# A change to a kernel

A Trainium2 kernel in raw Bass. Each change is traced through the code before it is run; then its result is given, and at the end why.

## The inputs

The reference program's inputs, by name, type and shape:

~~~text
x: float32 [625, 768]
src: int32 [20000]
dst: int32 [20000]
L0_gnn_W1s: float32 [768, 768]
L0_gnn_b1s: float32 [768]
L0_gnn_W1d: float32 [768, 768]
L0_gnn_b1d: float32 [768]
L0_gnn_attn1: float32 [8, 96]
L0_gnn_ln1_w: float32 [768]
L0_gnn_ln1_b: float32 [768]
L0_gnn_Wos: float32 [768, 768]
L0_gnn_bos: float32 [768]
L0_gnn_Wod: float32 [768, 768]
L0_gnn_bod: float32 [768]
L0_gnn_attno: float32 [1, 768]
L0_gnn_lno_w: float32 [768]
L0_gnn_lno_b: float32 [768]
L0_ffn_gate_w: float32 [768, 16]
L0_ffn_gate_b: float32 [16]
L0_ffn_fc1_w: float32 [16, 768, 1536]
L0_ffn_fc1_b: float32 [16, 1536]
L0_ffn_ln_w: float32 [16, 1536]
L0_ffn_ln_b: float32 [16, 1536]
L0_ffn_fc2_w: float32 [16, 1536, 768]
L0_ffn_fc2_b: float32 [16, 768]
~~~

## The kernel

This version passes the check below. Parts that the changes do not touch are left out, as marked.

~~~python
import concourse.bass as bass
from concourse import mybir
from contextlib import ExitStack, contextmanager
F32 = mybir.dt.float32
F16 = mybir.dt.float16
F32R = mybir.dt.float32r
I32 = mybir.dt.int32
ALU = mybir.AluOpType
ACT = mybir.ActivationFunctionType
AX = mybir.AxisListType
N, D, E_GNN = 625, 768, 20000
P, T = 125, 5
COLS = E_GNN // P
GROUPS = T * T
EB = 128
NQ, NQI = 256, 192
KD = D // 128
HALF = D // 2
SLOPE, EPS = 0.2, 1e-5
ABSENT = -1e30
G = 8
OCTETS = -(-((E_GNN + GROUPS * (EB - 1)) // EB) // G)
MIN_OCTETS = -(-(-(-E_GNN // EB)) // G)
INFLIGHT = 5
FOUR, BUFS = 4, 4
APART = ((0, 112), (112, P))
BESIDE, EVERY = 5, 5
LAST_COLUMN = (GROUPS - 1) * P + (GROUPS - 1) // 4 * 12
X, FF = 16, 1536
TOP = 3
KF = FF // 128
S = 128
SHARED = (N + S - 1) // S
MAXT = SHARED + (N * TOP + X * (S - 1)) // S
MINT = SHARED + (N * TOP + S - 1) // S
NTAB = MAXT + 1
@contextmanager
def stage(nc):
    used = []
    def sem(name):
        used.append(nc.alloc_semaphore(name))
        return used[-1]
    with ExitStack() as memory:
        yield memory, sem
        nc.clear_and_free_semaphores(used)
        nc.all_engine_barrier()
class Chain:
    def __init__(self, engine, sem):
        self.engine, self.sem, self.n = engine, sem, 0
    def __call__(self, ins):
        self.n += 1
        ins.then_inc(self.sem, 1)
        self.engine.wait_ge(self.sem, self.n)
def gnn_moe(nc, a, out):
    top = ExitStack()
    with top:
        def sb(name, shape, dt=F32, ctx=top):
            return ctx.enter_context(nc.sbuf_tensor(name, shape, dt))
        def dram(name, shape, dt=F32):
            return nc.dram_tensor(name, shape, dt, kind="Internal").ap()
        psum = top.enter_context(nc.psum_tensor("psum", [128, 8 * 512], F32))
# ... lines 62 to 66 left out
        before = sb("before", [P, P])
# ... lines 68 to 74 left out
def row_stats(nc, chain, src, width, stats, mv):
    parts = width // (384 if width == D else 512)
    step = width // parts
    for c in range(parts):
        last = nc.vector.bn_stats(stats[:, c, :], src[:, c * step:(c + 1) * step])
        if c < parts - 1:
            last.then_inc(chain.sem, 1)
            chain.n += 1
    chain(last)
    chain(nc.vector.bn_aggr(mv, stats[:, 0:parts, :].rearrange("p c s -> p (c s)")))
def graph_layers(nc, a, gnn, sb, dram, psum, bank, x_rows, ident, eps, before, ones):
    def gb(name, shape, dt=F32):
        return sb(name, shape, dt, gnn)
# ... lines 88 to 105 left out
    def inputs(k):
        p = ("W1s", "W1d", "b1s", "b1d", "attn1", "ln1_w", "ln1_b") if k == 0 else \
            ("Wos", "Wod", "bos", "bod", "attno", "lno_w", "lno_b")
        return [a["L0_gnn_" + n] for n in p]
# ... lines 110 to 112 left out
    def node_tiles(pe, q):
        word = pe.value_load(tile_words[0:1, bass.ds(q, 1)], min_val=0, max_val=36 * (64 ** 4 - 1) // 63)
        return [[((word >> (6 * u + 3 * side)) & 7).with_bounds(min_val=0, max_val=T - 1) for side in range(2)]
                for u in range(4)]
    def last_octet_of(eng):
        return eng.value_load(last_octet[0:1, 0:1], min_val=(MIN_OCTETS - 1) | 1, max_val=(OCTETS - 1) | 1)
# ... lines 119 to 122 left out
    for k in range(2):
        H = heads[k]
        HD = D // H
# ... lines 126 to 189 left out
        lin_row = sb(f"lin_row{k}", [128, H, N], F32, kept)
# ... lines 191 to 195 left out
        with stage(nc) as (project, sem):
# ... lines 197 to 218 left out
            def product(n):
                t, c = divmod(n, 2)
                return fs[:, t, :] if c == 0 else fd[:, t % 2, :]
            def half_bank(m):
                return bank[7] if k == 0 else bank[m % 4]
            ROOM = 1 if k == 0 else 4
            TAB_SET = 32 * (T + 1)
            def octets_after(m):
                return range(m * OCTETS // (2 * T), (m + 1) * OCTETS // (2 * T))
            def early_bank(m):
                return bank[(2, 3, 6, 7)[m % 4]]
# ... lines 230 to 304 left out
                def source_product(m):
                    t, h = divmod(m, 2)
                    pe.wait_ge(xT_ok, 2 * T)
                    pe.wait_ge(w_in[0], 16)
                    if m >= 4:
                        pe.wait_ge(early_copied, m - 3)
                    for kk in range(KD):
                        last = nc.tensor.matmul(early_bank(m)[0:P, 0:HALF], xT[:, kk, t * P:(t + 1) * P],
                                                weights[:, 0, kk, h * HALF:(h + 1) * HALF],
                                                start=(kk == 0), stop=(kk == KD - 1))
                    last.then_inc(early_ok, 1)
# ... lines 316 to 338 left out
            def order_act(act):
# ... lines 340 to 356 left out
                for n in range(2 * T):
                    act.wait_ge(turned, n + 1)
                    t, h = divmod(n, 2)
                    nc.scalar.copy(xT[:, 3 * h:3 * h + 3, t * P:(t + 1) * P],
                                   bank[6 + n % 2][:, 0:3 * P].rearrange("p (k n) -> p k n", k=3)).then_inc(xT_ok, 1)
                def copy_source(m):
                    t, h = divmod(m, 2)
                    act.wait_ge(early_ok, m + 1)
                    nc.scalar.copy(fs[0:P, t, h * HALF:(h + 1) * HALF], early_bank(m)[0:P, 0:HALF]).then_inc(early_copied, 1)
                for m in range(BESIDE - 1):
                    copy_source(m)
# ... lines 368 to 370 left out
                for i in range(COLS // FOUR):
# ... lines 372 to 376 left out
                    nc.scalar.activation(to_item[:, i % BUFS, 1, :], away_item[:, i % 2, :], ACT.Relu,
                                         scale=-1.0, bias=1.0).then_inc(item_hot_act, 1)
                    if i % EVERY == 1 and BESIDE - 1 + i // EVERY < 2 * T:
                        copy_source(BESIDE - 1 + i // EVERY)
                act.wait_ge(permuted, COLS // FOUR)
                for e in range(2):
                    nc.scalar.copy(col[:, e, 0:NQI], bank[e][:, 0:NQI]).then_inc(col_ok, 1)
                for e in range(2):
                    nc.scalar.copy(col16[:, e, :], bank[e][:, 0:NQI]).then_inc(col_ok, 1)
                act.wait_ge(row_turned, 1)
                nc.scalar.copy(row16[:].rearrange("q b e -> q (b e)"), bank[2][:]).then_inc(row_ok, 1)
            def order_dve(dve):
                link = Chain(dve, o_chain)
# ... lines 390 to 520 left out
                def tile_word():
                    link(nc.vector.scalar_tensor_tensor(out=item_tile[0:1, 0, :], in0=item_tile[0:1, 1, :], scalar=8.0,
                                                        in1=item_tile[0:1, 0, :], op0=ALU.mult, op1=ALU.add))
                    by_quad = item_tile[0:1, 0, :].rearrange("o (g u) -> o g u", u=4)
                    link(nc.vector.tensor_copy(words_f[:], by_quad[:, :, 0]))
                    for u in range(1, 4):
                        link(nc.vector.scalar_tensor_tensor(out=words_f[:], in0=by_quad[:, :, u], scalar=float(64 ** u),
                                                            in1=words_f[:], op0=ALU.mult, op1=ALU.add))
                    link(nc.vector.tensor_copy(tile_words[:], words_f[:]))
# ... lines 530 to 545 left out
            def hots(dve, o):
                if o >= 2:
                    dve.wait_ge(counted, o - 1)
                for e in range(2):
                    four = [EB, G // FOUR, P, FOUR]
                    last = nc.vector.tensor_tensor(hot[:, o % 2, e], iota_n.unsqueeze(1).to_broadcast(four),
                                                   col16[:, e, o * G:(o + 1) * G].rearrange("e (w u) -> e w u", u=FOUR)
                                                   .unsqueeze(2).to_broadcast(four), ALU.is_equal)
                last.then_inc(hot_ok, 1)
            def count(pe, o):
                words = [pe.value_load(column_words[0:1, 4 * o + v:4 * o + v + 1], min_val=0,
                                       max_val=LAST_COLUMN * 4097) for v in range(4)]
                pe.wait_ge(hot_ok, o + 1)
                for u in range(G):
                    word = words[u // 2]
                    at = ((word >> 12) if u % 2 else (word & 4095)).with_bounds(min_val=0, max_val=LAST_COLUMN)
                    last = nc.tensor.matmul(psum[0:P, bass.ds(at, P)], hot[:, o % 2, 1, u // FOUR, :, u % FOUR],
                                            hot[:, o % 2, 0, u // FOUR, :, u % FOUR],
                                            start=False, stop=False, skip_group_check=True)
                last.then_inc(counted, 1)
            with nc.Block() as block:
# ... lines 567 to 587 left out
                    def _(pool):
                        order_pool(pool)
                @block.scalar
                def _(act):
# ... lines 592 to 596 left out
                    if k == 1:
                        for n in range(2 * T):
                            act.wait_ge(turned, n + 1)
                            t, h = divmod(n, 2)
                            nc.scalar.copy(xT[:, 3 * h:3 * h + 3, t * P:(t + 1) * P],
                                           bank[4 + n % 4][:, 0:3 * P].rearrange("p (k n) -> p k n", k=3)
                                           ).then_inc(xT_ok, 1)
                    else:
                        act.wait_ge(tab_set, TAB_SET)
                    for n in range(2 * T):
                        t, c = divmod(n, 2)
                        if k == 1:
                            act.wait_ge(proj_read, 2 * (n + 1))
                        elif c == 0:
                            act.wait_ge(fs_ok, t + 1)
                        else:
                            act.wait_ge(proj_read, 2 * (t + 1))
                        nc.scalar.copy(parts[c][0][:, t, :], product(n)).then_inc(hi_ok, 1)
                    if k == 0:
                        act.wait_ge(counted, OCTETS)
                        for b in range(4):
                            nc.scalar.copy(flat[0:P, b * 500:(b + 1) * 500], bank[b][0:P, 0:500]).then_inc(copied, 1)
                        act.wait_ge(copied, 4)
                @block.tensor
                def _(pe):
                    if k == 0:
                        order_pe(pe)
                    for n in range(2 * T) if k == 1 else ():
                        t, h = divmod(n, 2)
                        if n >= 4:
                            pe.wait_ge(xT_ok, n - 3)
# ... lines 628 to 639 left out
                    for n in range(2 * T) if k == 1 else range(1, 2 * T, 2):
                        t, c = divmod(n, 2)
                        pe.wait_ge(xT_ok, 2 * t + 2)
                        pe.wait_ge(w_in[c], 16)
# ... lines 644 to 656 left out
                def _(dve):
# ... lines 658 to 668 left out
                    def low_part(n):
                        t, c = divmod(n, 2)
                        dve.wait_ge(hi_ok, n + 1)
                        nc.vector.tensor_tensor(parts[c][1][:, t, :], product(n), parts[c][0][:, t, :].bitcast(F32),
                                                ALU.subtract).then_inc(lo_ok, 1)
                    def linear_part(t):
                        link(nc.vector.tensor_tensor(prod[:], fs[:, t, :], attn_s[0:P, 0, :], ALU.mult))
                        nc.vector.tensor_reduce(lin[:, t, :], prod[:].rearrange("p (h d) -> p h d", h=H),
                                                AX.X, ALU.add).then_inc(lin_ok, 1)
                    for n in range(2 * T):
                        t, c = divmod(n, 2)
                        if k == 0 and c == 0:
                            dve.wait_ge(early_copied, 2 * t + 2)
                            nc.vector.tensor_tensor(fs[0:P, t, :], fs[0:P, t, :], vecs[0:P, 0, :], ALU.add).then_inc(fs_ok, 1)
# ... lines 683 to 688 left out
                        for h in range(2):
                            m = 2 * n + h if k == 1 else 2 * t + h
                            dve.wait_ge(proj_ok, m + 1)
                            if c == 1 and t >= 2 and h == 0:
                                dve.wait_ge(lo_ok, n - 3)
                                dve.wait_ge(hi_ok, n - 3)
                            nc.vector.tensor_tensor(product(n)[:, h * HALF:(h + 1) * HALF], half_bank(m)[0:P, 0:HALF],
                                                    vecs[0:P, c, h * HALF:(h + 1) * HALF], ALU.add).then_inc(proj_read, 1)
                            if h == 0 and n:
                                low_part(n - 1)
                            if h == 1 and c == 0:
                                dve.wait_ge(proj_read, m + 1)
                                if t:
# ... lines 702 to 708 left out
                    if k == 0:
                        dve.wait_ge(counted, OCTETS)
                        for b in range(4, 7):
                            width = min(500, T * N - b * 500)
                            link(nc.vector.tensor_copy(flat[0:P, b * 500:b * 500 + width], bank[b][0:P, 0:width]))
        with stage(nc) as (attend, sem):
            edges = ExitStack()
            pick = sb(f"pick{k}", [P, 4, 2, 2 * EB], F32R, edges)
            away = sb(f"away{k}", [P, 2, 4 * EB], F32, edges)
            rows = sb(f"rows{k}", [128, 4, 4 * EB], F16, edges)
            relu = sb(f"relu{k}", [EB, 4, 2 * D], F32, edges)
            logit = sb(f"logit{k}", [EB, G, H], F32, edges)
            idx = sb(f"idx{k}", [EB, G], I32, edges)
            row_in = [sem(f"row_in{k}{i}") for i in range(2)]
            go_act = sem(f"go_act{k}")
            (go, away_ok, pick_ok, z_ok, z_used, logit_ok, idx_ok) = (
                sem(f"{s}{k}") for s in ("go", "away_ok", "pick_ok", "z_ok", "z_used", "logit_ok", "idx_ok"))
            scattered = [sem(f"scattered{k}{u}") for u in range(G)]
            landed, lin_in = sem(f"landed{k}"), sem(f"lin_in{k}")
            A_PAIR = 1 if H > 1 else 2
            BY_ACT = 4 if H > 1 else 0
            if BY_ACT:
                act_sums = sem("act_sums")
            def edges_sp(sp):
                last = last_octet_of(sp)
                sp.sem_inc(landed, 1)
                for u in range(G):
                    sp.wait_ge(scattered[u], 16)
                    sp.sem_inc(landed, 1)
                for lo, hi in APART:
                    sp.dma_start(lin_row[lo:hi].rearrange("p h s -> p (h s)"),
                                 lin_tab[k].rearrange("h s -> (h s)").partition_broadcast(hi - lo)).then_inc(lin_in, 16)
                with sp.Fori(1, last + 1) as g:
                    for u in range(G):
                        sp.wait_ge(scattered[u], (g + 1) * 16)
                        sp.sem_inc(landed, 1)
                sp.wait_ge(lin_in, 32)
                sp.wait_ge(go_act, 2)
            def edges_pool(pool):
                def indices(half, g, again):
                    if again:
                        pool.wait_ge(landed, g * G + half * 4 - 3)
                    nc.gpsimd.tensor_copy(idx[:, half * 4:half * 4 + 4],
                                          slot_row[:, bass.ds(g * G + half * 4, 4)]).then_inc(idx_ok, 1)
                def scatter(u, g, done):
                    n = g * G + u
                    pool.wait_ge(idx_ok, g * 2 + u // 4 + 1)
                    if H > 1:
                        pool.wait_ge(logit_ok, g * 4 + u // 2 + 1)
                        if u % 2:
                            pool.wait_ge(act_sums, (g * 4 + u // 2 + 1) * BY_ACT)
                    else:
                        pool.wait_ge(z_used, n + 1)
                    pool.wait_ge(landed, done)
                    nc.gpsimd.sem_inc(go, 1)
                    nc.gpsimd.indirect_dma_start(
                        logit_tab[k], bass.IndirectOffsetOnAxis(ap=idx[:, u:u + 1], axis=0),
                        logit[:, u, :], None).then_inc(scattered[u], 16)
                last = last_octet_of(pool)
                indices(0, 0, False)
                indices(1, 0, False)
                for u in range(G):
                    scatter(u, 0, pool.value_load(landed_by[0:1, u:u + 1], min_val=1, max_val=G + 1))
                    if u == 6:
                        indices(0, 1, True)
                with pool.Fori(1, last + 1) as g:
                    word = pool.value_load(landed_words[0:1, bass.ds(g, 1)], min_val=0, max_val=8 ** G - 1)
                    for u in range(G):
                        since = ((word >> (3 * u)) & 7).with_bounds(min_val=0, max_val=7)
                        scatter(u, g, since + (g * G + u - 4))
                        if u == 2:
                            indices(1, g, True)
                        if u == 6:
                            indices(0, g + 1, True)
                pool.wait_ge(landed, last * G + G + 1)
                pool.sem_inc(go, 1)
            def edges_pe(pe):
                def sums(i, j, tiles, again):
                    pe.wait_ge(pick_ok, j + 1)
                    if again:
                        pe.wait_ge(z_used, (j - 1) * A_PAIR)
                    for v in range(2):
                        to = 3 * (i % 2) * 512 + v * D
                        for lo, hi in (((0, 512), (512, D)) if v == 0 else ((0, 256), (256, D))):
                            for side in range(2):
                                for half in range(2):
                                    last = nc.tensor.matmul(
                                        psum[0:EB, to + lo:to + hi], pick[:, i, v, side * EB:(side + 1) * EB],
                                        parts[side][half][:, bass.ds(tiles[2 * (i % 2) + v][side], 1), lo:hi]
                                        .rearrange("p o d -> p (o d)"),
                                        start=(side == 0 and half == 0), stop=(side == 1 and half == 1))
                    last.then_inc(z_ok, 1)
                last = last_octet_of(pe)
                def octet(g, again):
                    for i in range(4):
                        if i % 2 == 0:
                            tiles = node_tiles(pe, g * 2 + i // 2)
                        sums(i, g * 4 + i, tiles, again or i >= 2)
                octet(0, False)
                octet(1, True)
                with pe.Fori(1, (last >> 1) + 1) as h:
                    octet((h * 2).with_bounds(min_val=2, max_val=NQI // G - 2), True)
                    octet((h * 2 + 1).with_bounds(min_val=3, max_val=NQI // G - 1), True)
            def edges_act(act):
                def load_rows(i, j):
                    act.dma_start(rows[:, i:i + 2, :].rearrange("p i e -> p (i e)"),
                                  row_tab[bass.ds(j * 2, 4), :].rearrange("v e -> (v e)")
                                  .partition_broadcast(128)).then_inc(row_in[i // 2], 16)
                def late_sums(i, j):
                    act.wait_ge(logit_ok, j + 1)
                    for c in range(BY_ACT):
                        h = H - BY_ACT + c
                        at = D + h * HD
                        nc.scalar.activation(relu[:, i, at:at + HD], relu[:, i, at:at + HD], ACT.Copy,
                                             accum_out=logit[:, 2 * i + 1, h:h + 1]).then_inc(act_sums, 1)
                def picks(i, j, g, again):
                    act.wait_ge(row_in[i // 2], (g + 1) * 16)
                    nc.scalar.activation(away[:, i % 2, :], rows[0:P, i, :], ACT.Abs,
                                         bias=minus_node[:]).then_inc(away_ok, 1)
                    act.wait_ge(away_ok, j + 1)
                    if i % 2:
                        load_rows(i - 1, j + 3)
                    if again:
                        act.wait_ge(z_ok, j - 3)
                    nc.scalar.activation(pick[:, i].rearrange("p v e -> p (v e)"), away[:, i % 2, :], ACT.Relu,
                                         scale=-1.0, bias=1.0).then_inc(pick_ok, 1)
# ... lines 835 to 847 left out
                for i in range(2):
                    act.wait_ge(row_in[i], last * 16 + 32)
                    act.sem_inc(go_act, 1)
            def edges_dve(dve):
                def weigh(i, j, again):
                    dve.wait_ge(z_ok, j + 1)
                    if again:
                        dve.wait_ge(logit_ok, j - 3)
                        dve.wait_ge(act_sums, (j - 3) * BY_ACT)
                    nc.vector.scalar_tensor_tensor(
                        out=relu[:, i, :].rearrange("p (v d) -> p v d", v=2),
                        in0=psum[0:EB, 3 * (i % 2) * 512:3 * (i % 2) * 512 + 2 * D].rearrange("p (v d) -> p v d", v=2),
                        scalar=0.0, in1=attn_s[:, 1:2, :].to_broadcast([128, 2, D]),
                        op0=ALU.max, op1=ALU.mult).then_inc(z_used, 1)
                def head_sums(i, j, again):
                    dve.wait_ge(z_used, j + 1)
                    if again:
                        dve.wait_ge(landed, 2 * (j - 3) + 1)
                    here = 2 * H - BY_ACT
                    nc.vector.tensor_reduce(logit[:, 2 * i:2 * i + 2, :].rearrange("p v h -> p (v h)")[:, 0:here],
                                            relu[:, i, 0:here * HD].rearrange("p (h d) -> p h d", h=here),
                                            AX.X, ALU.add).then_inc(logit_ok, 1)
                def dots(i, j, again):
                    dve.wait_ge(z_ok, j + 1)
                    if again:
                        dve.wait_ge(z_used, 2 * (j - 3))
                    for v in range(2):
                        if again:
                            dve.wait_ge(landed, 2 * (j - 4) + v + 2)
                        at = 3 * (i % 2) * 512 + v * D
                        last = nc.vector.scalar_tensor_tensor(
                            out=relu[:, i, v * D:(v + 1) * D], in0=psum[0:EB, at:at + D], scalar=0.0,
                            in1=attn_s[:, 1, :], op0=ALU.max, op1=ALU.mult, accum_out=logit[:, 2 * i + v, :])
                        last.then_inc(z_used, 1)
# ... lines 882 to 887 left out
                    with dve.Fori(1, last + 1) as g:
                        for i in range(4):
                            weigh(i, g * 4 + i, True)
                            head_sums((i + 3) % 4, g * 4 + i - 1, True)
                    head_sums(3, last * 4 + 3, True)
                else:
                    for i in range(4):
                        dots(i, i, False)
                    with dve.Fori(1, last + 1) as g:
                        for i in range(4):
                            dots(i, g * 4 + i, True)
            edges.close()
            layer.close()
            HEADS, RING = T * H, max(2 * H, 4)
            LEAD, AHEAD = (4, 3) if H > 1 else (2, 1)
            pair = sb(f"pair{k}", [P, 2, N, H], F32, attend)
            prob = sb(f"prob{k}", [P, RING, N], F32, attend)
            probT = sb(f"probT{k}", [P, 2, T, P], F32, attend)
            least = sb(f"least{k}", [P, RING], F32, attend)
            den = sb(f"den{k}", [P, RING], F32, attend)
            rden = sb(f"rden{k}", [P, H], F32, attend)
            o = sb(f"o{k}", [P, 2, D], F32, attend)
            o_neg = sb(f"o_neg{k}", [P, 2, D], F32, attend)
            pair_in = [sem(f"pair_in{k}{u}") for u in range(2)]
            x_in_again, shifted, normed = sem(f"x_in_again{k}"), sem(f"shifted{k}"), sem(f"normed{k}")
            if k == 1:
                x_and_b = sb("x_and_b", [P, T, D], F32, attend)
            (sum_ok, exp_ok, prob_ok, turned, probT_ok, summed, achain, neg_ok, elu_ok, std_ok, mul_ok, var_ok,
             added, o_used) = (
                sem(f"{s}{k}") for s in ("sum_ok", "exp_ok", "prob_ok", "p_turned", "probT_ok", "summed", "achain",
                                         "neg_ok", "elu_ok", "std_ok", "mul_ok", "a_var_ok", "added", "o_used"))
            def attend_sp(sp):
                tab = logit_tab[k][0:N * N, :].rearrange("(t p s) h -> t p (s h)", t=T, p=P)
                for t in range(T):
                    if t >= 2:
                        sp.wait_ge(sum_ok, (t - 1) * H)
                    if t == 1:
                        sp.wait_ge(pair_in[0], 32)
                    for lo, hi in APART:
                        sp.dma_start(pair[lo:hi, t % 2].rearrange("p s h -> p (s h)"),
                                     tab[t, lo:hi, :]).then_inc(pair_in[t % 2], 16)
                if k == 1:
                    for lo, hi in APART:
                        sp.dma_start(x_and_b[lo:hi], a["x"].rearrange("(t p) d -> p t d", p=P)[lo:hi]
                                     ).then_inc(x_in_again, 16)
            def attend_pool(pool):
                for t in range(T):
                    pool.wait_ge(mul_ok, 2 * t + 2)
                    if t >= 2:
                        pool.wait_ge(o_used, t - 1)
                    nc.gpsimd.tensor_scalar(o_neg[:, t % 2, :], o[:, t % 2, :], 0.0, None, ALU.min).then_inc(neg_ok, 1)
                    if k == 0:
                        pool.wait_ge(elu_ok, t + 1)
                        nc.gpsimd.tensor_tensor(x_rows[:, t, :], x_rows[:, t, :], o_neg[:, t % 2, :],
                                                ALU.add).then_inc(added, 1)
            def attend_pe(pe):
                def turn(n):
                    b = 4 + 2 * (n % 2)
                    pe.wait_ge(prob_ok, n + 1)
                    if n >= 2:
                        pe.wait_ge(probT_ok, 2 * (n - 1))
                    for c in range(T):
                        to = bank[b][0:P, c * P:(c + 1) * P] if c < 4 else bank[b + 1][0:P, 0:P]
                        last = nc.tensor.transpose(to, prob[:, n % RING, c * P:(c + 1) * P], ident[0:P, 0:P])
                    last.then_inc(turned, 1)
                def weighted_sum(n):
                    t, h = divmod(n, H)
                    pe.wait_ge(probT_ok, 2 * (n + 1))
                    if t >= 2 and h == 0:
                        pe.wait_ge(mul_ok, 2 * (t - 1))
                    for lo, w in ([(h * HD, HD)] if H > 1 else [(0, HALF), (HALF, HALF)]):
                        for c in range(T):
                            last = nc.tensor.matmul(
                                bank[2 * (t % 2) + lo // HALF][0:P, lo % HALF:lo % HALF + w],
                                probT[:, n % 2, c, :], fs[:, c, lo:lo + w], start=(c == 0), stop=(c == T - 1))
                    last.then_inc(summed, 1)
                turn(0)
                for n in range(HEADS):
                    if n + 1 < HEADS:
                        turn(n + 1)
                    weighted_sum(n)
            def attend_act(act):
                def exps(n):
                    act.wait_ge(sum_ok, n + 1)
                    nc.scalar.activation(prob[:, n % RING, :], prob[:, n % RING, :], ACT.Exp, scale=-1.0,
                                         bias=least[:, n % RING:n % RING + 1]).then_inc(exp_ok, 1)
                def copy_turned(n):
                    act.wait_ge(turned, n + 1)
                    if n >= 2:
                        act.wait_ge(summed, n - 1)
                    b = 4 + 2 * (n % 2)
                    nc.scalar.copy(probT[:, n % 2, 0:4, :].rearrange("p c q -> p (c q)"),
                                   bank[b][0:P, 0:4 * P]).then_inc(probT_ok, 1)
                    nc.scalar.copy(probT[:, n % 2, 4, :], bank[b + 1][0:P, 0:P]).then_inc(probT_ok, 1)
                def elu(t):
                    act.wait_ge(neg_ok, t + 1)
                    nc.scalar.activation(o_neg[:, t % 2, :], o_neg[:, t % 2, :], ACT.Exp).then_inc(elu_ok, 1)
                for n in range(AHEAD):
                    exps(n)
                for n in range(HEADS):
                    t, h = divmod(n, H)
                    if n + AHEAD < HEADS:
                        exps(n + AHEAD)
                    copy_turned(n)
                    if H > 1 and t and h == 5:
                        elu(t - 1)
                    if H == 1 and t >= 2:
                        elu(t - 2)
                for t in range(T - 1 if H > 1 else T - 2, T):
                    elu(t)
                act.wait_ge(var_ok, 1)
                nc.scalar.activation(std[:], mv[:, :, 1], ACT.Sqrt, bias=eps[0:P, :]).then_inc(std_ok, 1)
            def attend_dve(dve):
                link = Chain(dve, achain)
                def sums(n):
                    t, h = divmod(n, H)
                    if h == 0:
                        dve.wait_ge(pair_in[t % 2], 32 * (t // 2 + 1))
                    if n >= RING:
                        dve.wait_ge(turned, n - RING + 1)
                    nc.vector.tensor_tensor_reduce(prob[:, n % RING, :], pair[:, t % 2, :, h], lin_row[0:P, h, :],
                                                   1.0, -2 * ABSENT, ALU.add, ALU.min,
                                                   least[:, n % RING:n % RING + 1]).then_inc(sum_ok, 1)
                def weigh(n):
                    dve.wait_ge(exp_ok, n + 1)
                    nc.vector.tensor_tensor_reduce(prob[:, n % RING, :], prob[:, n % RING, :], counts[0:P, n // H, :],
                                                   1.0, 0.0, ALU.mult, ALU.add,
                                                   den[:, n % RING:n % RING + 1]).then_inc(prob_ok, 1)
                def scale(t):
                    dve.wait_ge(prob_ok, (t + 1) * H)
                    at = t * H % RING
                    link(nc.vector.tensor_scalar(rden[:], den[:, at:at + H], 1e-30, None, ALU.max))
                    link(nc.vector.reciprocal(rden[:], rden[:]))
                    dve.wait_ge(summed, (t + 1) * H)
                    for c in range(2):
                        hh = max(H // 2, 1)
                        by = rden[:, (c * hh) % H:(c * hh) % H + hh]
                        nc.vector.tensor_tensor(
                            o[:, t % 2, c * HALF:(c + 1) * HALF].rearrange("p (h d) -> p h d", h=hh),
                            bank[2 * (t % 2) + c][0:P, 0:HALF].rearrange("p (h d) -> p h d", h=hh),
                            by.unsqueeze(2).to_broadcast([P, hh, HALF // hh]), ALU.mult).then_inc(mul_ok, 1)
                def finish(t):
# ... lines 1030 to 1039 left out
                    link(nc.vector.scalar_tensor_tensor(out=x_rows[:, t, :], in0=x_rows[:, t, :], scalar=mv[:, t, 0:1],
                                                        in1=vecs[0:P, 3, :], op0=ALU.subtract, op1=ALU.mult))
                for n in range(LEAD):
                    sums(n)
                for n in range(HEADS):
                    t, h = divmod(n, H)
                    if n + LEAD < HEADS:
                        sums(n + LEAD)
                    weigh(n)
                    if H > 1:
                        if t and h == 3:
                            scale(t - 1)
                        if t and h == 7:
                            finish(t - 1)
                    else:
# ... lines 1055 to 1081 left out
                def _(sp):
                    edges_sp(sp)
                    attend_sp(sp)
                @block.gpsimd
                def _(pool):
                    edges_pool(pool)
                    attend_pool(pool)
                @block.tensor
                def _(pe):
                    edges_pe(pe)
                    attend_pe(pe)
                @block.scalar
                def _(act):
                    edges_act(act)
                    attend_act(act)
                @block.vector
                def _(dve):
                    edges_dve(dve)
                    attend_dve(dve)
        kept.close()
def mixture(nc, a, out, moe, sb, dram, bank, x_space, x_rows, ident, eps, before, ones):
    def mb(name, shape, dt=F32):
        return sb(name, shape, dt, moe)
# ... lines 1105 to 1117 left out
    RAW = 3
    EARLY, LATE = range(RAW), range(RAW, KD)
# ... lines 1120 to 1132 left out
    def first_part(c):
        return nc.scalar.copy(w1_hi[:, c, :], w1_in_rows[:, c % RAW, :])
    def second_part(c):
        return nc.vector.tensor_tensor(w1_lo[:, c, :], w1_in_rows[:, c % RAW, :], w1_hi[:, c, :].bitcast(F32),
                                       ALU.subtract)
    with stage(nc) as (ff, sem):
        def fb(name, shape, dt=F32):
            return sb(name, shape, dt, ff)
# ... lines 1141 to 1198 left out
        row_in = [sem(f"row_in{u}") for u in range(2)]
        tokens_in, idx_ok, xg_in, y_out, go = (sem(s) for s in ("tokens_in", "idx_ok", "xg_in", "y_out", "e_go"))
        out_idx_in, y_ok = sem("out_idx_in"), sem("y_ok")
        w1_used, w2_used, x_turned, xgT_ok, h_turned, hT_ok = (
# ... lines 1203 to 1208 left out
        with nc.Block() as block:
            def final_tile(eng):
                return eng.value_load(last_tile[0:1, 0:1], min_val=MINT - 1 - SHARED, max_val=MAXT - 1 - SHARED) + SHARED
            def group_of(eng, j):
                return eng.value_load(tile_group[0:1, bass.ds(j, 1)], min_val=0, max_val=X)
            @block.sync
            def _(sp):
                def load_w1(e, g):
                    for c in range(KD):
                        sp.wait_ge(w1_ok, g * KD + c + 1 - RAW)
                        sp.sem_inc(go_sp, 1)
                        sp.dma_start(w1_in_rows[:, c % RAW, :], fc1_w[bass.ds(e, 1), c * 128:(c + 1) * 128, :]
                                     .rearrange("o p n -> (o p) n")).then_inc(w1_in[c], 16)
                def load_w2(e, before):
                    for c in range(KD):
                        sp.wait_ge(w2_used, before * KD + c + 1)
                        sp.sem_inc(go_sp, 1)
                        sp.dma_start(w2[:, 2 * c:2 * c + 2, :], fc2_w[bass.ds(e, 1), c * 256:(c + 1) * 256, :]
                                     .rearrange("o (k p) n -> (o p) k n", p=128)).then_inc(w2_in[c], 16)
                def row_of(table, g, top):
                    return sp.value_load(table[0:1, bass.ds(g, 1)], min_val=0, max_val=top)
                for c in EARLY:
                    sp.dma_start(w1_in_rows[:, c, :], fc1_w[0, c * 128:(c + 1) * 128, :]).then_inc(w1_in[c], 16)
# ... lines 1232 to 1282 left out
            def _(pool):
                def load_row(j, n, of, again):
                    e = 0 if isinstance(of, int) and of < SHARED else \
                        pool.value_load(tile_expert[0:1, bass.ds(of, 1)], min_val=0, max_val=X - 1)
                    if again:
                        pool.wait_ge(spread, 4 * j + n - 1)
                        pool.sem_inc(go, 1)
                    v = (fc1_b, ln_w, ln_b, fc2_b)[n]
                    nc.gpsimd.dma_start(row[:, n % 2, 0:v.shape[1]], v[bass.ds(e, 1), :]).then_inc(row_in[n % 2], 16)
                def spread_row(j, n, again):
                    if again:
                        used, times = ((biased, 3 * j), (centred, j), (hn_ok, j), (y_sb, 2 * (j - 1)))[n]
                        pool.wait_ge(used, times)
                    pool.wait_ge(row_in[n % 2], 16 * (2 * j + n // 2 + 1))
                    nc.gpsimd.sem_inc(go, 1)
                    width = (FF, FF, FF, D)[n]
                    nc.gpsimd.partition_broadcast(all_rows[:, n * FF:n * FF + width], row[:, n % 2, 0:width]).then_inc(spread, 1)
                def gather(j, again):
                    if again:
                        pool.wait_ge(x_turned, j - SHARED)
                    nc.gpsimd.tensor_copy(slot_idx[:], tokens[:, bass.ds(j - SHARED, 1), :]
                                          .rearrange("s o i -> s (o i)")).then_inc(idx_ok, 1)
                    pool.wait_ge(idx_ok, j - SHARED + 1)
                    nc.gpsimd.sem_inc(go, 1)
                    nc.gpsimd.indirect_dma_start(xg[:], None, token_rows,
                                                 bass.IndirectOffsetOnAxis(ap=slot_idx[:, 0:1], axis=0)).then_inc(xg_in, 16)
                def add_rows(j):
                    pool.wait_ge(y_ok, j + 1)
                    nc.gpsimd.sem_inc(go, 1)
                    nc.gpsimd.indirect_dma_start(out, bass.IndirectOffsetOnAxis(ap=out_idx[:, 0:1], axis=0),
                                                 y[:], None, bounds_check=N - 1, oob_is_err=False,
                                                 compute_op=ALU.add).then_inc(y_out, 16)
                def scatter_choices(ns):
                    for n in ns:
                        t, c = divmod(n, TOP)
                        if t:
                            pool.wait_ge(scattered[c], 16 * t)
                        at = c * T + t
                        nc.gpsimd.indirect_dma_start(
                            choice_token[c], bass.IndirectOffsetOnAxis(ap=slot_i[:, at:at + 1], axis=0),
                            choice[:, c, t, :], None).then_inc(scattered[c], 16)
                def tile(j, before, again, add=True):
# ... lines 1325 to 1332 left out
                    spread_row(j, 2, again)
                    if isinstance(j, int) and j + 1 == SHARED:
                        pool.wait_ge(tables_ok, 1)
                        pool.wait_ge(tokens_in, 16)
                        pool.wait_ge(token_out, 48)
                    load_row(j + 1, 0, j + 1, True)
                    if isinstance(j, int) and j + 1 == SHARED:
                        gather(j + 1, False)
                    spread_row(j, 3, again)
# ... lines 1342 to 1372 left out
                pool.wait_ge(row_in[1], 16 * (2 * (end + 1) + 1))
                pool.sem_inc(go, 1)
                load_row(end + 1, 3, end, False)
                pool.wait_ge(y_sb, 2 * end)
# ... lines 1377 to 1386 left out
                def turn_tokens(j, again):
                    pe.wait_ge(xg_in, 16 * (j - SHARED + 1))
                    for c in range(KD):
                        last = nc.tensor.transpose(bank[5 + c // 4][:, (c % 4) * S:(c % 4 + 1) * S],
                                                   xg[:, c * 128:(c + 1) * 128], ident[:])
                    last.then_inc(x_turned, 1)
# ... lines 1393 to 1405 left out
                def turn_hidden(j):
                    pe.wait_ge(hn_ok, j + 1)
                    pe.wait_ge(xgT_ok, 2 * (j + 2))
                    pe.wait_ge(xgT_lo_ok, 2 * (j + 2))
                    for b in range(3):
                        for u in range(4):
                            c = 4 * b + u
                            last = nc.tensor.transpose(bank[5 + b][:, u * S:(u + 1) * S],
                                                       h[:, c * 128:(c + 1) * 128], ident[:])
                        last.then_inc(h_turned, 1)
# ... lines 1416 to 1429 left out
                def turn_rows():
                    for n in range(2 * T):
                        t, half = divmod(n, 2)
                        pe.wait_ge(xf_ok, t + 1)
                        if n >= 4:
                            pe.wait_ge(xfT_ok, n - 3)
                        for u in range(3):
                            c = 3 * half + u
                            last = nc.tensor.transpose(bank[3 + n % 4][:, u * P:(u + 1) * P],
                                                       xf[:, t, c * 128:(c + 1) * 128], ident[0:P, 0:P])
                        last.then_inc(x_turned_ok, 1)
                def scores():
                    pe.wait_ge(g_in, 32)
                    for t in range(T):
                        pe.wait_ge(xfT_ok, 2 * t + 2)
                        for c in range(KD):
                            last = nc.tensor.matmul(bank[7][0:P, t * X:(t + 1) * X], xfT[:, c, t * P:(t + 1) * P],
                                                    gw[:, c, :], start=(c == 0), stop=(c == KD - 1))
                    last.then_inc(score_ok, 1)
                def positions():
                    pe.wait_ge(consts, 2)
                    pe.wait_ge(sel_ok, 1)
                    for t in range(T):
                        for c in range(t + 1):
                            nc.tensor.matmul(bank[3][0:P, HALF + t * X:HALF + (t + 1) * X],
                                             before16[:] if c == t else ones16[:],
                                             sel[:, c, :], start=(c == 0), stop=(c == t))
                    for c in range(T):
                        last = nc.tensor.matmul(bank[4][0:P, HALF:HALF + X], ones16[:], sel[:, c, :],
                                                start=(c == 0), stop=(c == T - 1))
                    last.then_inc(pos_ok, 1)
# ... lines 1461 to 1486 left out
            def _(act):
                def copy_tokens(j):
                    if isinstance(j, int) and j < SHARED:
                        if j:
                            act.wait_ge(w1_used, j * KD)
                        at = slice(j * S, min((j + 1) * S, N))
                        for lo, hi in ((0, 4), (4, KD)):
                            nc.scalar.copy(xgT_hi[:, lo:hi, 0:at.stop - at.start], xfT[:, lo:hi, at]).then_inc(xgT_ok, 1)
                        return
                    act.wait_ge(x_turned, j - SHARED + 1)
                    act.wait_ge(w1_used, j * KD)
                    nc.scalar.copy(xgT_hi[:, 0:4, :].rearrange("p k s -> p (k s)"), bank[5][:]).then_inc(xgT_ok, 1)
                    nc.scalar.copy(xgT_hi[:, 4:6, :].rearrange("p k s -> p (k s)"), bank[6][:, 0:2 * S]).then_inc(xgT_ok, 1)
                def first_parts(g, slices, tiles):
                    for c in slices:
                        act.wait_ge(w1_in[c], 16 * (g + 1))
                        act.wait_ge(w1_used, (tiles - 1) * KD + c + 1)
                        first_part(c).then_inc(w1_hi_ok, 1)
                def hidden(j):
                    for b in range(3):
                        act.wait_ge(biased, 3 * j + b + 1)
                        nc.scalar.activation(h[:, b * 512:(b + 1) * 512], h[:, b * 512:(b + 1) * 512],
                                             ACT.Gelu).then_inc(gelu_ok, 1)
                    act.wait_ge(aggr_ok, j + 1)
                    nc.scalar.activation(std[:], mv[:, 1:2], ACT.Sqrt, bias=eps[:]).then_inc(std_ok, 1)
                def copy_hidden(j, again):
                    for b in range(3):
                        act.wait_ge(h_turned, 3 * j + b + 1)
                        if again:
                            act.wait_ge(w2_used, j * KD)
                        nc.scalar.copy(hT[:, 4 * b:4 * b + 4, :].rearrange("p k s -> p (k s)"),
                                       bank[5 + b][:]).then_inc(hT_ok, 1)
                def load_out_slots(j, again):
                    if again:
                        act.wait_ge(y_out, 16 * j)
                    act.dma_start(out_idx[:], slot_token[bass.ds(j * S, S), :]).then_inc(out_idx_in, 16)
                def shared_parts(slices):
                    for c in slices:
                        act.wait_ge(w1_in[c], 16)
                        if c >= RAW:
                            act.wait_ge(w1_ok, c + 1 - RAW)
                        first_part(c).then_inc(w1_hi_ok, 1)
# ... lines 1529 to 1579 left out
                def second_parts(g, slices, tiles):
                    for c in slices:
                        dve.wait_ge(w1_hi_ok, g * KD + c + 1)
                        dve.wait_ge(w1_used, (tiles - 1) * KD + c + 1)
                        second_part(c).then_inc(w1_ok, 1)
# ... lines 1585 to 1627 left out
                def output(j, again, last=False):
                    dve.wait_ge(spread, 4 * (j + 1) + (1 if last else 4))
                    dve.wait_ge(w2_used, KD * (j + 1))
                    if again:
                        dve.wait_ge(y_out, 16 * j)
                    for b in range(2):
                        nc.vector.tensor_tensor(y[:, b * HALF:(b + 1) * HALF], bank[3 + b][:, 0:HALF],
                                                all_rows[:, 3 * FF + b * HALF:3 * FF + (b + 1) * HALF], ALU.add).then_inc(y_sb, 1)
                    dve.wait_ge(y_sb, 2 * (j + 1))
                    dve.wait_ge(out_idx_in, 16 * (j + 1))
                    nc.vector.tensor_scalar(y[:], y[:], out_idx[:, 1:2].bitcast(F32), None, ALU.mult).then_inc(y_ok, 1)
# ... lines 1639 to 1738 left out
                def merge():
                    dve.wait_ge(parts_in, 16 * TOP)
                    for c in range(1, TOP):
                        link(nc.vector.tensor_tensor(parts[:, 0], parts[:, 0], parts[:, c], ALU.add))
                    link(nc.vector.tensor_scalar(is_real[:], parts[:, 0, :, 1], 0.0, None, ALU.is_gt))
                    link(nc.vector.tensor_tensor(first_f[:], parts[:, 0, :, 0], spare_f[:], ALU.subtract))
                    link(nc.vector.tensor_tensor(first_f[:], first_f[:], is_real[:], ALU.mult))
                    link(nc.vector.tensor_tensor(first_f[:], first_f[:], spare_f[:], ALU.add))
                    link(nc.vector.tensor_copy(first_i[:, :, 1].bitcast(F32), parts[:, 0, :, 1]))
                    nc.vector.tensor_copy(first_i[:, :, 0], first_f[:]).then_inc(merged, 1)
# ... lines 1749 to 1768 left out
                def shared_parts(slices):
                    for c in slices:
                        dve.wait_ge(w1_hi_ok, c + 1)
                        second_part(c).then_inc(w1_ok, 1)
# ... lines 1773 to 1792 left out
def kernel(**inputs):
# ... lines 1794 to 1799 left out
    for name in inputs:
        v = _np.ascontiguousarray(inputs[name])
        arrays[f"in_{name}"] = v
        args[name] = nc.dram_tensor(f"in_{name}", v.shape, _mybir.dt.from_np(v.dtype), kind="ExternalInput").ap()
    out = nc.dram_tensor("out_0", (N, D), F32, kind="ExternalOutput").ap()
# ... lines 1805 to 1808 left out
~~~

## The check

Each version is built for the chip and then run in the instruction-level simulator with its race detector on. The run must end, and the outputs must be finite and agree with the reference within bounds. A version can fail by a data race, a semaphore race, a deadlock, NaN or inf, wrong values, a read of memory that it has not written, or a refusal by the build. The simulator fills memory that was never written with NaN and refuses most reads of bytes that still belong to an earlier tile. The race detector takes semaphore waits and drains, with what follows from them, as order. Queue order serves between TensorE's matmuls and transposes, except in the row-tile case below; on another engine it does not order a compute instruction's write after an earlier compute instruction's read, whatever the distance. It also counts as data races, when nothing orders them, two engines on one PSUM bank and 32-partition quadrant, reads included; two matmuls from different row tiles of one tiling mode into one bank and quadrant; and two Pool instructions in which different Q7 cores both read or both write the same 16 partitions, the cores being counted from each operand's start partition. A wait on an engine's compute instruction covers its earlier compute instructions. Most reads of SBUF or PSUM bytes last written under another tensor's name are refused, padding included.

## Change 1, to the kernel above

~~~diff
--- before.py
+++ after.py
@@ -724,7 +724,7 @@
             (go, away_ok, pick_ok, z_ok, z_used, logit_ok, idx_ok) = (
                 sem(f"{s}{k}") for s in ("go", "away_ok", "pick_ok", "z_ok", "z_used", "logit_ok", "idx_ok"))
             scattered = [sem(f"scattered{k}{u}") for u in range(G)]
-            landed, lin_in = sem(f"landed{k}"), sem(f"lin_in{k}")
+            landed, lin_in, indices_done = sem(f"landed{k}"), sem(f"lin_in{k}"), sem(f"indices_done{k}")
             A_PAIR = 1 if H > 1 else 2
             BY_ACT = 4 if H > 1 else 0
             if BY_ACT:
@@ -744,6 +744,7 @@
                         sp.sem_inc(landed, 1)
                 sp.wait_ge(lin_in, 32)
                 sp.wait_ge(go_act, 2)
+                sp.wait_ge(indices_done, 1)
             def edges_pool(pool):
                 def indices(half, g, again):
                     if again:
@@ -782,6 +783,8 @@
                             indices(0, g + 1, True)
                 pool.wait_ge(landed, last * G + G + 1)
                 pool.sem_inc(go, 1)
+                pool.wait_ge(idx_ok, last * 2 + 3)
+                pool.sem_inc(indices_done, 1)
             def edges_pe(pe):
                 def sums(i, j, tiles, again):
                     pe.wait_ge(pick_ok, j + 1)
@@ -903,6 +906,9 @@
             pair = sb(f"pair{k}", [P, 2, N, H], F32, attend)
             prob = sb(f"prob{k}", [P, RING, N], F32, attend)
             probT = sb(f"probT{k}", [P, 2, T, P], F32, attend)
+            if H > 1:
+                by_head = sb("by_head", [P, H, N], F32, attend)
+                apart = sem("apart")
             least = sb(f"least{k}", [P, RING], F32, attend)
             den = sb(f"den{k}", [P, RING], F32, attend)
             rden = sb(f"rden{k}", [P, H], F32, attend)
@@ -920,7 +926,7 @@
                 tab = logit_tab[k][0:N * N, :].rearrange("(t p s) h -> t p (s h)", t=T, p=P)
                 for t in range(T):
                     if t >= 2:
-                        sp.wait_ge(sum_ok, (t - 1) * H)
+                        sp.wait_ge(apart if H > 1 else sum_ok, (t - 1) * H)
                     if t == 1:
                         sp.wait_ge(pair_in[0], 32)
                     for lo, hi in APART:
@@ -967,6 +973,13 @@
                         turn(n + 1)
                     weighted_sum(n)
             def attend_act(act):
+                def take_apart(n):
+                    t, h = divmod(n, H)
+                    if h == 0:
+                        act.wait_ge(pair_in[t % 2], 32 * (t // 2 + 1))
+                    if t:
+                        act.wait_ge(sum_ok, n - H + 1)
+                    nc.scalar.copy(by_head[:, h, :], pair[:, t % 2, :, h]).then_inc(apart, 1)
                 def exps(n):
                     act.wait_ge(sum_ok, n + 1)
                     nc.scalar.activation(prob[:, n % RING, :], prob[:, n % RING, :], ACT.Exp, scale=-1.0,
@@ -982,10 +995,16 @@
                 def elu(t):
                     act.wait_ge(neg_ok, t + 1)
                     nc.scalar.activation(o_neg[:, t % 2, :], o_neg[:, t % 2, :], ACT.Exp).then_inc(elu_ok, 1)
+                FIRST = LEAD + 2
+                if H > 1:
+                    for n in range(FIRST):
+                        take_apart(n)
                 for n in range(AHEAD):
                     exps(n)
                 for n in range(HEADS):
                     t, h = divmod(n, H)
+                    if H > 1 and n + FIRST < HEADS:
+                        take_apart(n + FIRST)
                     if n + AHEAD < HEADS:
                         exps(n + AHEAD)
                     copy_turned(n)
@@ -1001,11 +1020,14 @@
                 link = Chain(dve, achain)
                 def sums(n):
                     t, h = divmod(n, H)
-                    if h == 0:
+                    if H > 1:
+                        dve.wait_ge(apart, n + 1)
+                    else:
                         dve.wait_ge(pair_in[t % 2], 32 * (t // 2 + 1))
                     if n >= RING:
                         dve.wait_ge(turned, n - RING + 1)
-                    nc.vector.tensor_tensor_reduce(prob[:, n % RING, :], pair[:, t % 2, :, h], lin_row[0:P, h, :],
+                    table = by_head[:, h, :] if H > 1 else pair[:, t % 2, :, h]
+                    nc.vector.tensor_tensor_reduce(prob[:, n % RING, :], table, lin_row[0:P, h, :],
                                                    1.0, -2 * ABSENT, ALU.add, ALU.min,
                                                    least[:, n % RING:n % RING + 1]).then_inc(sum_ok, 1)
                 def weigh(n):
~~~

### Trace

1. Hunks, in order.
   - A semaphore `indices_done{k}` is created for both layers.
   - `edges_sp` gains a final wait on it.
   - `edges_pool` gains a wait on `idx_ok` and one increment of `indices_done`.
   - For H > 1, an SBUF tensor `by_head` [125, H, 625] F32 and a semaphore `apart` are added.
   - `attend_sp` waits on `apart` instead of `sum_ok` before reusing a `pair` half (H > 1).
   - `attend_act` gains `take_apart(n)`, which copies strided `pair` to dense `by_head`.
   - The ACT loop issues it six ahead at the start, then one per trip.
   - `sums` on DVE waits on `apart` and reads `by_head` (H > 1).

2. H for layer 0. `heads` is in left-out lines, but `h == 7` and `BY_ACT = 4` fit H = 8, used below. Then HEADS = 40, RING = 16, LEAD = 4, AHEAD = 3, FIRST = 6. Layer 1 takes the `H == 1` paths. `apart` and `by_head` are therefore made once, with no duplicate name between the layers. In layer 1 the expression `apart if H > 1 else sum_ok` picks `sum_ok`.

3. Count for `idx_ok`. Before the loop, `indices(0, 0)`, `indices(1, 0)` and `indices(0, 1)` give 3. Each trip g = 1..last gives two more. The total is 3 + 2·last, exactly `pool.wait_ge(idx_ok, last * 2 + 3)`. For last = 1 this is 5; for last = 23 it is 49. The wait can be met, and only by all the copies.

4. Does the new SP wait close a cycle? Pool first waits `landed >= last * G + G + 1`. SP raises `landed` by 1, then 8, then 8 per trip, reaching 8·last + 9 before it waits for `lin_in`, `go_act` or `indices_done`. Pool's path needs nothing that SP does later, so there is no cycle. `indices_done` has one increment and one wait per layer.

5. Bytes under `by_head`. After `edges.close()` and `layer.close()`, the new tensors lie over those areas: `pair` 40,000 B, `prob` 40,000, `probT` 5,000, then `by_head` 20,000, which moves `least`, `den`, `o` and the rest up. Could an old access be unordered against the new writers?
   - `relu` and `logit`: DVE's `head_sums` raise `logit_ok`, and ACT's `late_sums` raise `act_sums`. Pool's `scatter` waits for both, and SP waits `scattered[u]` for the last octet before loading `pair`.
   - `pick`: PE's reads precede `z_ok`, then `z_used`, `logit_ok` and the same chain.
   - `rows`: trailing prefetches are covered by `row_in[i]` at `last * 16 + 32`, then `go_act`.
   - `idx` and `slot_row`: the copy for octet last + 1 feeds no scatter, so the old chain missed it. The new `idx_ok` wait, `indices_done` and SP's wait now put it before the `pair` DMA.
   ACT's first `by_head` write waits `pair_in[0] >= 32`, and DVE's first `prob` write waits `apart >= 1`, which follows it. Every printed old access is ordered. Part of `edges_act` is left out, so a trailing pick there cannot be followed.

6. Does DVE lose an order by dropping its `pair_in` wait? It needed both `pair` and `lin_row`. SP issues the `pair` DMA after `lin_in >= 32`; ACT waits for that DMA's full count; DVE waits on ACT's completed copy. The chain carries `lin_row` and the edge order to DVE. The Trainium skill's DMA page says that only the full count means landed; two DMAs at 16 each give the 32 awaited.

7. `pair` reuse. At t = 2, SP waits `apart >= 8`: `take_apart(0..7)`, every reader of half 0, has completed. At t = 3 it waits 16, covering n = 8..15 on half 1; at t = 4 it waits 24. DVE no longer reads `pair` in layer 0. Counts on `pair_in[0]` go 32, 64, 96, and the later loads cannot start until ACT has passed the earlier value. So no early increments mix in.

8. `by_head` hazards.
   - RAW: `sums(n)` waits `apart >= n + 1`, the copy of that same n.
   - WAR: `take_apart(n)` with t ≥ 1 waits `sum_ok >= n - 7`. For n = 8 that is 1, `sums(0)`, the previous reader of head 0; for n = 21, 14 covers `sums(13)`; for n = 39, 32 covers `sums(31)`.
   - Coverage: each copy writes all 625 elements on 125 partitions before the read of the same extent. `APART` loads partitions 0..112 and 112..125 of `pair`, so ACT reads no unwritten row.

9. Deadlock, opening trips. ACT issues copies 0..5 with only `pair_in[0]` awaited. DVE's `sums(0..3)` proceed, then `exps(0..2)`. At ACT trip 0, `take_apart(6)` needs no sum and `exps(3)` needs `sum_ok >= 4`. At trip 1, `take_apart(7)` brings `apart` to 8, freeing SP's t = 2 load. At trip 2, `take_apart(8)` needs `pair_in[1]`, whose load waited only for `pair_in[0]`. It also needs `sum_ok >= 1`, already met.

10. Middle trips. DVE trip n needs `sums(n + 4)`, hence the copy from ACT trip n − 2. That copy needs `sum_ok >= n - 3`, and reaching it requires ACT to finish trip n − 3, whose `copy_turned(n - 3)` needs `weigh(n - 3)`, done at DVE trip n − 3. All dependencies point back.
    At a tile boundary t = 1: `scale(0)` at DVE trip 11 waits `summed >= 8`, needing `copy_turned(7)` at ACT trip 7; that trip's `take_apart(13)` needs `sum_ok >= 6`. `elu(0)` at ACT trip 13 needs `mul_ok` from DVE trip 11, and DVE's `sums(15)` there used the copy of ACT trip 9. `finish(0)` at DVE trip 15 comes after `sums(19)`, copied at ACT trip 13 ahead of `elu(0)`. The left-out waits of `finish` can concern ACT only up to that `elu`. For the last trips, copy 39 comes at ACT trip 33, with `sum_ok >= 32` reached by DVE trip 27. No cycle appears.

11. Operand legality. `nc.scalar.copy(by_head[:, h, :], pair[:, t % 2, :, h])` is F32 SBUF to SBUF, with step 8 elements on the free axis and partition dim 0. ScalarE may read and write SBUF. The DVE inputs `by_head` and `lin_row[0:P]` both start at partition 0. The copied values are identical, so arithmetic is unchanged.

12. Space. Visible layer-0 tensors: `pair` 40,000, `prob` 40,000, `probT` 5,000, `by_head` 20,000, `lin_row` 20,000, `fs` and `x_rows` 15,360 each, `counts` 12,500 if float32, `o` with `o_neg` 12,288: about 180,500 of roughly 213,000 B. `vecs` at perhaps 15 KiB still fits. Other unseen allocations keep the total from being formed exactly.

13. Forecast. Nothing printed fails. The riskiest access is the reuse of edge-stage bytes by the shifted tensors, `idx` in particular. It is closed by `pool.wait_ge(idx_ok, last * 2 + 3)` with `sp.wait_ge(indices_done, 1)`. The `by_head` overwrite is closed by `act.wait_ge(sum_ok, n - H + 1)`. Residual risk lies in unseen space and the left-out end of `edges_act`. A pass is expected.

Verdict before the run: it passes the check (chance of passing: 86 in 100).

### Result

The version passed the check. It also gave the right result on a Trainium2 chip.

## Why change 1 passed

A near version failed with a data race:

~~~text
RaceCondition: Single-core race (core 0)
WRITE(by_head) without proper synchronization with prior op WRITE(idx0) which is Pool instruction #283, but this WRITE is only synchronized with Pool instructions through #278.
Prior Instruction I-4306 :  PL TensorCopy out=[dt.int32@idx0_set:[[8, 128], [1, 4]]] in=[dt.int32@slot_row_set:R[Pool_tmp_4309][[200, 128], [1, 4]]]  update:S[idx_ok0]++1
Current Instruction I-6764 : ACT TensorCopy out=[dt.float32@by_head_set+4375:[[5000, 125], [1, 625]]] in=[dt.float32@pair0_set+7:[[10000, 125], [8, 625]]]  update:S[apart]++1
~~~

From that version to this one:

~~~diff
--- before.py
+++ after.py
@@ -725,5 +725,5 @@
                 sem(f"{s}{k}") for s in ("go", "away_ok", "pick_ok", "z_ok", "z_used", "logit_ok", "idx_ok"))
             scattered = [sem(f"scattered{k}{u}") for u in range(G)]
-            landed, lin_in = sem(f"landed{k}"), sem(f"lin_in{k}")
+            landed, lin_in, indices_done = sem(f"landed{k}"), sem(f"lin_in{k}"), sem(f"indices_done{k}")
             A_PAIR = 1 if H > 1 else 2
             BY_ACT = 4 if H > 1 else 0
@@ -745,4 +745,5 @@
                 sp.wait_ge(lin_in, 32)
                 sp.wait_ge(go_act, 2)
+                sp.wait_ge(indices_done, 1)
             def edges_pool(pool):
                 def indices(half, g, again):
@@ -783,4 +784,6 @@
                 pool.wait_ge(landed, last * G + G + 1)
                 pool.sem_inc(go, 1)
+                pool.wait_ge(idx_ok, last * 2 + 3)
+                pool.sem_inc(indices_done, 1)
             def edges_pe(pe):
                 def sums(i, j, tiles, again):
~~~

The riskiest place is the memory under `by_head`. The tensor lies over the edge stage's bytes, and Pool's final prefetch, `indices(0, g + 1, True)` at g = last, feeds no scatter. The last `scatter(7, last)` waits only `idx_ok >= last * 2 + 2`, while that copy is increment `last * 2 + 3`. So SP's waits on `scattered[u]`, which count DMA completions, do not cover it.

The near version shows the result. ACT's `by_head` write at element offset 4375 (head 7 × 625) was unordered with a Pool TensorCopy into `idx0`; it was synchronized only through #278, and the copy is #283. The copy's register-held source and its first four columns fit that last prefetch (likely; the message gives no trip).

Here `pool.wait_ge(idx_ok, last * 2 + 3)` awaits the copy's completion, then `indices_done` passes it to SP, whose wait precedes the `pair` DMA; ACT waits for that DMA's full 32. Without the wait, the bare `sem_inc` would prove nothing: the Trainium skill's PSUM page says sequencer instructions do not wait for engine completion.

In the kernel before the change, the printed attend tensors of layer 0 end below head 7's bytes, so likely nothing overwrote `idx`. The deciding rule is the checker's, shown by the message: off TensorE, an engine's write to reused bytes needs an order from the earlier accesses to them, by semaphore waits or drains and what follows from them.

The trace in hindsight. Step 5 decided it: it picked out the prefetched copy for octet last + 1, said "the old chain missed it", and followed the new order to the `pair` DMA. The near version's message names the same pair of tensors. Step 3's count recounts: 3 copies before the loop plus 2 per trip.

Step 2's H = 8 was inferred; the message's strides 5000 = 8 × 625 and 10000 = 2 × 625 × 8 confirm it. Step 12 guessed the type of `counts` and could not form the total; the pass settles that the space suffices. Step 5 left open the left-out lines of `edges_act`, and step 10 reasoned about those of `finish` without seeing them; the pass settles both for this run.

To carry over. When a new tensor shifts allocations over an earlier stage's bytes, look for prefetches in that stage that nothing consumes, and check that a completion wait counts the very last one before the first write of the new tensor.
